# A change to a kernel

A Trainium2 kernel in raw Bass. Each change is traced through the code before it is run; then its result is given, and at the end why.

## The inputs

From the reference program:

~~~python
kernel_name = 'mk_adj_ffn_d2_adj_r2_0c82df'
~~~

The reference program's inputs, by name, type and shape:

~~~text
x: float32 [8, 1024, 128]
adj: int32 [8, 1024, 1024]
L0_gnn_W: float32 [256, 128]
L0_gnn_b: float32 [128]
L0_ffn_Wg: float32 [128, 8]
L0_ffn_bg: float32 [8]
L0_ffn_W1: float32 [8, 128, 512]
L0_ffn_b1: float32 [8, 512]
L0_ffn_W2: float32 [8, 512, 128]
L0_ffn_b2: float32 [8, 128]
L1_gnn_Wq: float32 [128, 128]
L1_gnn_Wk: float32 [128, 128]
L1_gnn_Wv: float32 [128, 128]
L1_gnn_Wo: float32 [128, 128]
L1_gnn_bo: float32 [128]
L1_ffn_router_w1: float32 [128, 64]
L1_ffn_router_b1: float32 [64]
L1_ffn_router_w2: float32 [64, 6]
L1_ffn_router_b2: float32 [6]
L1_ffn_expert_w1: float32 [6, 128, 128]
L1_ffn_expert_b1: float32 [6, 128]
L1_ffn_expert_w2: float32 [6, 128, 128]
L1_ffn_expert_b2: float32 [6, 128]
L1_ffn_expert_w3: float32 [6, 128, 128]
L1_ffn_expert_b3: float32 [6, 128]
~~~

## The kernel

This version passes the check below. Parts that the changes do not touch are left out, as marked.

~~~python
from contextlib import ExitStack
import concourse.bass as bass
from concourse import mybir
F32 = mybir.dt.float32
BF16 = mybir.dt.bfloat16
F16 = mybir.dt.float16
U8 = mybir.dt.uint8
I32 = mybir.dt.int32
U32 = mybir.dt.uint32
ALU = mybir.AluOpType
ACT = mybir.ActivationFunctionType
AX = mybir.AxisListType
GRAPHS, NODES, C = 8, 1024, 128
P = 128
TILES = NODES // P
HALF = 512
HTILES = HALF // P
SLOTS = 25
TOP = 32
ROUNDS = TOP // 8
ROWS = NODES + 1
E0, HID0 = 8, 512
HC = HID0 // P
E1, RH = 6, 64
EP = 8
HEADS, D = 8, 16
PARTS = 3
PAIRS = 6
QPART = [0, 1, 0, 1, 2, 0]
KPART = [0, 0, 1, 1, 0, 2]
SROWS = PAIRS * D
GH = 4
BIG = float(2 ** 30)
LOWEST = -3.0e38
EPS = 1e-5
BLOCKS = 2 * TILES + E0 - 1
PER_GROUP = 4
GROUPS = (BLOCKS + PER_GROUP - 1) // PER_GROUP
Y_GROUP = 2
Y_GROUPS = (BLOCKS + Y_GROUP - 1) // Y_GROUP
WOWN = 4
WRING = WOWN + 2
WCOLS = 2 * HID0
FETCHED = 2
POOLED = FETCHED - 1
ORDER1 = [(hf, e) for hf in range(2) for e in range(E1)]
CLASS_SLOTS = (8, 16)
def group_of(j):
    g = j // Y_GROUP
    return g, j == min(BLOCKS, (g + 1) * Y_GROUP) - 1
# ... lines 51 to 65 left out
def merge(streams, held):
    s, done = [], set()
    heads = [0] * len(streams)
    known = {step for stream in streams for _, step, _ in stream}
    while any(h < len(stream) for h, stream in zip(heads, streams)):
        best = None
        for n, stream in enumerate(streams):
            if heads[n] == len(stream):
                continue
            when, step, after = stream[heads[n]]
            if any(a in known and a not in done for a in after) or best and best[0] <= when:
                continue
            taken = {name: list(held[name]) for name in held}
            for name, key, _ in signals(step):
                if name in BANKS:
                    if len(taken[name]) >= BANKS[name]:
                        before = taken[name][-BANKS[name]]
                        if before in known and before not in done and before != step:
                            break
                    taken[name].append(empties(step, key))
            else:
                best = when, n, step, taken
        _, n, step, taken = best
        heads[n] += 1
        done.add(step)
        for name in held:
            held[name][:] = taken[name][-4:]
        s.append(step)
    return s
def over(begin, end, steps):
    return [(begin + (end - begin) * n / len(steps), step, after) for n, (step, after) in enumerate(steps)]
def chained(times, steps):
    return [(t, step, (steps[n - 1],) if n else ()) for n, (t, step) in enumerate(zip(times, steps))]
def schedule(late, att, unit, near, load):
    n1 = len(ORDER1)
    streams = []
# ... lines 102 to 108 left out
    streams.append([(0.0, k, ()) for k in tail])
# ... lines 110 to 121 left out
        streams.append(over(33, 128, experts) + [(128.0, ("store",), ())])
    rest = []
    if near:
        rest.append([(16.0 * (t - POOLED) + 1.0, ("pmax", t), (("fetch", t),)) for t in range(POOLED, TILES)])
        rest.append([(16.0 * (t - POOLED) - 14.0, ("fetch", t), (("pmax", t - 1),)) for t in range(FETCHED, TILES)])
    if att or not unit:
        streams += rest
    if att:
        scores = []
        for t in range(TILES):
            scores.append((("mask", t), (("load_mask", t),)))
            for h in range(HEADS):
                scores.append((("s", t, h), ()))
                if h == 2 and t + 1 < TILES:
                    scores.append((("load_mask", t + 1), (("mask", t),)))
        streams.append(over(9, 130, scores))
    if unit:
        first = [("xs", 0), ("xs", 1)] + [("wl", j) for j in range(WRING)]
        blocks = [(("xT", 0), (("xs", 0),))]
# ... lines 141 to 155 left out
        streams.append([(0.0, k, ()) for k in first] + over(7, 116, blocks))
    held = {"A": [], "H": [], "Y": []}
    s = merge([k for k in streams if k], held) + [("shift",)]
    streams = []
    if att:
        streams.append(chained((0.1, 1.5), [("mparts",), ("mT",)]))
        values = []
        groups = [(qh, g) for qh in range(2) for g in range(2)]
        for n, (qh, g) in enumerate(groups):
            for kc in range(TILES):
                values.append((("st", qh, g, kc), (("mT",),)))
                if kc == 1 and n > 0:
                    values.append((("fin", *groups[n - 1]), ()))
                if kc == 3 and n == 2:
                    values.append((("proj", 0), ()))
                if kc > 0:
                    values.append((("av", qh, g, kc - 1), ()))
            values.append((("av", qh, g, TILES - 1), ()))
        streams.append(over(5, 118, values))
    if near:
        graphs = chained((0.2, 5, 5.1, 12, 17, 23, 27, 27.1),
                         [("gT",), ("gnn",), ("gnn_add",), ("lnv", 1), ("ln", 1), ("t0",), ("lg0",), ("cha", 0)])
        if not unit:
            graphs.insert(1, (0.3, ("bias",), ()))
        graphs += [(47.0, ("rank",), (("comb",),)), (54.0, ("disp",), ()),
                   (56.0, ("chb", 0), (("comb",),)), (57.0, ("chc", 0), ())]
        streams.append(graphs)
    if unit and att:
# ... lines 184 to 186 left out
                        (75.0, ("next_mask",), ())])
    elif unit:
        s += [("fetch_y",), ("comb",), ("lnv", 2), ("ln", 2), ("qT",), ("qk", 0), ("qk", 1), ("next_mask",),
              ("stack",), ("v",)] + merge(rest, held)
    if load:
        streams.append([(7.0, ("load_x",), (("gT",),)), (19.0, ("lnv", 0), ()), (23.0, ("ln", 0), ()),
                        (28.0, ("store_x",), ())])
# ... lines 194 to 204 left out
        streams.append([(30.0 + 35.0 * t, ("fetch", t), (("find", t), ("store_x",), ("pmax", t - 1)))
                        for t in range(FETCHED)])
        streams.append([(105.0 + 17.0 * t, ("pmax", t), (("fetch", t),)) for t in range(POOLED)])
    s += merge([k for k in streams if k], held)
    if unit and att:
        s += [("stack",), ("v",)]
    if att:
        s += [("fin", 1, 1), ("proj", 1)]
    if load and not near:
        s.append(("load_w",))
    return s
def signals(step):
    k = step[0]
    H = lambda *key: [("H", key, 1)]
    Y = lambda *key: [("Y", key, 1)]
    A = lambda *key: [("A", key, 1)]
# ... lines 221 to 261 left out
        return (H("qk", i, 0) + H("qk", i, 1) + [("q1", ("q1", i, 0), 1), ("q1", ("q1", i, 1), 1),
                ("parts", step, 1), ("pd", step, 16)])
    if k == "stack":
        return [("stack", step, 2 * 16 * PAIRS)]
    if k == "v":
        return H("v", 0) + H("v", 1)
    if k == "t0":
# ... lines 269 to 287 left out
        return H(*step)
    if k == "dn":
        g, last = group_of(step[1])
        return Y("y", g) if last else [("dn", step, 1)]
    if k == "yst":
        return [(f"yst{step[1] % 2}", step, 16)]
    if k == "fetch_y":
# ... lines 295 to 303 left out
    if k == "mparts":
        return [("mp", step, 1)]
    if k == "mT":
        return Y("mT", 0) + Y("mT", 1) + [("ms", step, 16 * PARTS)]
    if k == "st":
        return [("A", (*step, pr), 1) for pr in range(2)]
    if k == "av":
# ... lines 311 to 322 left out
BANKS = {"A": 2, "H": 2, "Y": 2}
class Pass:
    def __init__(self, before, late, att, unit, near, load):
        self.late, self.att, self.unit, self.near, self.load = late, att, unit, near, load
        self.steps = schedule(late, att, unit, near, load)
        self.start = dict(before)
        self.place, self.bank, ring = {}, {}, dict(before["ring"])
        count = {}
        for step in self.steps:
            for name, key, much in signals(step):
                if name in BANKS:
                    n = ring.get(name, 0)
                    ring[name] = n + 1
                    self.bank[key] = f"{name}{n % BANKS[name]}"
                    name = "bank"
                    count[self.bank[key]] = count.get(self.bank[key], 0) + 1
                    self.place[name, key] = count[self.bank[key]]
                else:
                    count[name] = count.get(name, 0) + much
                    self.place[name, key] = count[name]
        self.count = count
        self.ring = ring
    def after(self, times):
        if times > 1:
            assert all((self.ring[n] - self.start["ring"].get(n, 0)) % BANKS[n] == 0 for n in self.ring)
        end = {n: self.start.get(n, 0) + times * c for n, c in self.count.items()}
        return {**self.start, **end, "ring": self.ring}
def graph_kernel(nc, x, adj, gW, gb, Wg, bg, wpack, b1, b2, Wq, Wk, Wv, Wo, bo,
                 rw1, rb1, rw2, rb2, ew1, eb1, ew2, eb2, ew3, eb3, out):
    ctx = ExitStack()
    with ctx:
        def sb(name, shape, dt=F32):
            return ctx.enter_context(nc.sbuf_tensor(name, shape, dt))
        def sem(name):
            return ctx.enter_context(nc.semaphore(name))
        table = nc.dram_tensor("table", (ROWS, C), F32, kind="Internal").ap()
        parts_dram = nc.dram_tensor("parts_dram", (2, PARTS, P, NODES), BF16, kind="Internal").ap()
        sorted_x = nc.dram_tensor("sorted_x", (BLOCKS * P, C), F32, kind="Internal").ap()
        sorted_y = nc.dram_tensor("sorted_y", (BLOCKS * P, C), F32, kind="Internal").ap()
# ... lines 362 to 367 left out
        rows_y = sb("rows_y", [P, 2, PER_GROUP * C])
        picked_y = rows_cols[:, :].rearrange("p (j c) -> p j c", c=C)
        xn2 = picked_y[:, 0:TILES, :]
        XQ = picked_y[:, TILES:2 * TILES, :]
        CT = rows_y[:, 0, :]
        ctxn = rows_y[:, 1, :].rearrange("p (t c) -> p t c", c=C)
        Wat_sb = sb("Wat_sb", [P, 4, C])
        rw1_sb = sb("rw1_sb", [P, RH])
        rw2_sb = sb("rw2_sb", [RH, E1])
# ... lines 377 to 422 left out
        G = sb("G", [P, 2, CLASS_SLOTS[0], C])
# ... lines 424 to 430 left out
        XT = sb("XT", [P, NODES])
        XT2 = sb("XT2", [P, NODES])
        XB = sb("XB", [P, NODES])
        st = sb("st", [P, TILES, 6])
        mvs, sds, sqs, rstds = ([sb(f"{name}{i}", [P, TILES, *more]) for i in range(4)]
                                for name, more in (("mv", (2,)), ("sd", ()), ("sq", ()), ("rstd", ())))
        lg = sb("lg", [P, TILES, EP])
# ... lines 438 to 448 left out
        WT = sb("WT", [2 * TILES * EP, P])
# ... lines 450 to 454 left out
        HB = sb("HB", [P, 2, HC, HALF])
        adjm = sb("adjm", [P, NODES], I32)
        drop = sb("drop", [P, TILES])
        mask = sb("mask", [P, TILES, NODES], BF16)
        QS = sb("QS", [P, HEADS, NODES], BF16)
        KS = sb("KS", [P, HEADS, NODES], BF16)
        VS = sb("VS", [P, TILES, HEADS * (D + 1) + 32 - (D + 1)])
        VH = VS[:, :, 0:HEADS * (D + 1)].rearrange("p t (h e) -> p t h e", e=D + 1)
        parts = sb("parts", [P, PARTS, NODES], BF16)
        junk = parts[:, 0, :]
        MX = sb("MX", [P, HEADS, TILES])
        mrest = sb("mrest", [P, HEADS * TILES])
        mparts = sb("mparts", [P, PARTS, P], BF16)
        mT = sb("mT", [P, PARTS, P], BF16)
        rden = sb("rden", [P, HTILES, GH])
        XF = XT2
        rest = tmp
# ... lines 472 to 475 left out
        ring_banks = {
            "A": [ctx.enter_context(nc.psum_tensor(f"PA{i}", [P, NODES], F32)) for i in range(2)],
            "H": [ctx.enter_context(nc.psum_tensor(f"PH{i}", [P, HALF], F32)) for i in range(2)],
            "Y": [ctx.enter_context(nc.psum_tensor(f"PY{i}", [P, HALF], F32)) for i in range(2)],
# ... lines 480 to 488 left out
        s_slot = sem("weight_slot_given_up")
        s_bt = sem("bias_columns_copied")
        S = {name: sem(words) for name, words in {
# ... lines 492 to 495 left out
            "adjm": "mask_adjacency_loaded", "adjmf": "mask_adjacency_used",
            "idx": "slot_indices_ready", "gat0": "neighbours_fetched0", "gat1": "neighbours_fetched1",
            "dg": "degree_excess_ready", "cat": "degree_class_ready", "aggr": "aggregate_ready", "q1": "first_part_ready",
            "parts": "parts_ready", "pd": "parts_stored", "stack": "stacks_loaded",
            "dl": "router_input_ready", "ed": "router_exp_ready", "wts": "expert_weights_ready",
            "pk": "picks_ready", "tt": "column_sums_copied", "pos": "places_ready", "bb": "block_biases_ready", "dsp": "rows_dispatched",
            "xs0": "sorted_rows_loaded0", "xs1": "sorted_rows_loaded1", "dn": "block_done",
            "wl0": "block_weights_loaded0", "wl1": "block_weights_loaded1", "wl2": "block_weights_loaded2",
            "wl3": "block_weights_loaded3", "wl4": "block_weights_loaded4", "wl5": "block_weights_loaded5",
            "yst0": "block_rows_stored0", "yst1": "block_rows_stored1", "gy": "expert_rows_fetched", "cmb": "experts_joined",
            "mp": "max_parts_ready", "ms": "max_rows_stacked", "out": "stored"}.items()}
        state = {n: 1 for n in free} | {"out": 16, "ring": {}}
        passes = []
        for g in range(-3, GRAPHS + 1):
# ... lines 510 to 515 left out
        def over_passes(eng, body):
            for g, ps in passes:
                if g == 1:
                    with eng.Fori(0, GRAPHS - 4) as turn:
                        body(ps, turn, turn + 1)
                else:
                    body(ps, 0, g)
        def reached(ps, turn, name, key=None):
            here = ps.place[name, key] if key is not None else 0
            return turn * ps.count.get(name, 0) + (ps.start.get(name, 0) + here)
        def at(ps, turn, name, key=None):
            return S[name], reached(ps, turn, name, key)
        def tile_in(ps, turn, t):
            return at(ps, turn, f"adj{t % 2}", ("load_adj", t))
        def psum(ps, key):
            return ring_banks[ps.bank[key][0]][int(ps.bank[key][1])]
        def ring_place(ps, turn, key):
            name = ps.bank[key]
            return name, turn * ps.count[name] + (ps.start[name] + ps.place["bank", key])
        def is_free(ps, turn, key):
            name, v = ring_place(ps, turn, key)
            return free[name], v - 1
        def is_taken(ps, turn, key):
            name, v = ring_place(ps, turn, key)
            return free[name], v
        def is_full(ps, turn, key):
            name, v = ring_place(ps, turn, key)
            return full[name], v - 1
        def filled(ps, key):
            return full[ps.bank[key]], 1
        def emptied(ps, key):
            return free[ps.bank[key]], 1
        x_v = x.rearrange("b (t p) c -> b p t c", p=P)
        adj_v = adj.rearrange("b (t p) m -> b t p m", p=P)
# ... lines 550 to 552 left out
        parts_v = parts_dram.rearrange("s k (h d) n -> s k d h n", d=D)
# ... lines 554 to 556 left out
        def held_by(eng, pad, pool=False):
            if pool:
                eng.tensor_tensor(pad[0:1, 0:1], pad[0:1, 1:2], pad[0:1, 2:3], ALU.add)
                eng.drain()
            else:
                eng.memset(pad[0:1, 0:1], 0.0)
# ... lines 563 to 579 left out
        N_LOADS = 16 * (len(loads) + len(late_loads))
        N_CONST = 11
        @block.sync
        def _(sp):
# ... lines 584 to 587 left out
            def body(ps, turn, b):
                for step in ps.steps:
# ... lines 590 to 633 left out
                    elif kind == "load_adj":
# ... lines 635 to 637 left out
                        elif ps.near:
                            sp.wait_ge(*at(ps, turn, "adjf"))
                        sp.dma_start(adj_sb[:, t % 2, :], adj_v[b + 3, t, :, :]).then_inc(S[f"adj{t % 2}"], 16)
                    elif kind == "load_mask":
                        t = step[1]
                        sp.wait_ge(*at(ps, turn, "adjmf", ("mask", t - 1)))
                        sp.dma_start(adjm[:, :], adj_v[b, t, :, :]).then_inc(S["adjm"], 16)
                    elif kind == "next_mask":
                        if ps.att:
                            sp.wait_ge(*at(ps, turn, "adjmf", ("mask", TILES - 1)))
                        sp.dma_start(adjm[:, :], adj_v[b + 1, 0, :, :]).then_inc(S["adjm"], 16)
                    elif kind == "qk":
                        i = step[1]
                        sp.wait_ge(*at(ps, turn, "parts", step))
                        sp.dma_start(parts_dram[i, :, :, :].rearrange("k p n -> p k n"),
                                     parts[:, :, :]).then_inc(S["pd"], 16)
                    elif kind == "stack":
                        sp.wait_ge(*at(ps, turn, "pd", ("qk", 1)))
                        if ps.att:
                            sp.sem_inc(s_slot, 1)
                            sp.wait_ge(*is_full(ps, turn, ("st", 1, 1, TILES - 1, 1)))
                        stacks = [(i, stack, j, k) for i, (stack, which) in enumerate(((QS, QPART), (KS, KPART)))
                                  for j, k in enumerate(which)]
                        for n, (i, stack, j, k) in enumerate(stacks):
                            if ps.att and n == len(stacks) - 1:
                                sp.wait_ge(*is_full(ps, turn, ("av", 1, 1)))
                            sp.dma_start(stack[D * j:D * j + D, :, :],
                                         parts_v[i, k, :, :, :]).then_inc(S["stack"], 16)
                    elif kind == "mT":
                        sp.wait_ge(*is_taken(ps, turn, ("mT", 1)))
                        for k in range(PARTS):
                            sp.dma_start(QS[SROWS + k:SROWS + k + 1, :, :].rearrange("o h n -> o (h n)"),
                                         mT[0:HEADS * TILES, k, :]).then_inc(S["ms"], 16)
                    elif kind == "store":
                        sp.wait_ge(*is_taken(ps, turn, ("y1", len(ORDER1) - 1)))
                        sp.dma_start(out_v[b - 1, :, :, :], res_f[:, :, :]).then_inc(S["out"], 16)
            over_passes(sp, body)
# ... lines 675 to 714 left out
                def fetch(s, times=1):
                    pool.indirect_dma_start(
                        G[:, t % 2, s, :] if s < few else G_more[:, s - few, :], None, table,
                        bass.IndirectOffsetOnAxis(slot_idx[:, t, s:s + 1], axis=0),
                        bounds_check=ROWS - 1, oob_is_err=False).then_inc(S[f"gat{t % 2}"], 16 * times)
# ... lines 720 to 764 left out
        def _(dve):
            def settle(ins):
                dve.drain()
                return ins
            def moments(ps, turn, i):
                if i == 0:
                    dve.wait_ge(*at(ps, turn, "xin", ("load_x",)))
                src, mv, sd = (xn0, res_n, res_m, res_f)[i], mvs[i], sds[i]
                for t in range(TILES):
                    dve.bn_stats(st[:, t, :], src[:, t, :])
                dve.drain()
                for t in range(TILES):
                    dve.bn_aggr(mv[:, t, :], st[:, t, :])
                dve.drain()
                settle(dve.tensor_scalar(sd[:, :], mv[:, :, 1], EPS, None, ALU.add).then_inc(S["var"], 1))
# ... lines 780 to 830 left out
                def most(slots):
                    if slots == SLOTS:
                        settle(dve.tensor_tensor(G_more[:, 0:8, :], G_more[:, 0:8, :], G_more[:, 8:16, :], ALU.max))
                    if slots > few:
                        settle(dve.tensor_tensor(g[:, :, :], g[:, :, :], G_more[:, 0:8, :], ALU.max))
                    settle(dve.tensor_tensor(g[:, 0:4, :], g[:, 0:4, :], g[:, 4:8, :], ALU.max))
                    settle(dve.tensor_tensor(g[:, 0:2, :], g[:, 0:2, :], g[:, 2:4, :], ALU.max))
                    if slots == SLOTS:
                        settle(dve.tensor_tensor(g[:, 0, :], g[:, 0, :], G_more[:, 16, :], ALU.max))
                    settle(dve.scalar_tensor_tensor(out=agg[:, t, :], in0=g[:, 0, :], scalar=floor[:, t:t + 1],
                                                    in1=g[:, 1, :], op0=ALU.max, op1=ALU.max))
# ... lines 842 to 945 left out
            def join_experts(ps, turn, step):
                dve.wait_ge(*at(ps, turn, "gy", ("fetch_y",)))
                held_by(dve, dve_pad)
                for i in range(2):
                    for t in range(TILES):
                        ins = dve.scalar_tensor_tensor(out=res_m[:, t, :], in0=picked_y[:, i * TILES + t, :],
                                                       scalar=kept_w[:, i, t:t + 1], in1=res_m[:, t, :],
                                                       op0=ALU.mult, op1=ALU.add)
                    if i == 1:
                        ins.then_inc(S["cmb"], 1)
                    dve.drain()
# ... lines 957 to 999 left out
            def split_parts(ps, turn, i):
                for hf in range(2):
                    cols = half[hf]
                    key = ("qk", i, hf)
                    dve.wait_ge(*at(ps, turn, "q1", ("q1", i, hf)))
                    ins = dve.tensor_tensor(rest[:, :], psum(ps, key)[:, :], parts[:, 0, cols], ALU.subtract)
                    ins.then_inc(*emptied(ps, key))
                    dve.drain()
                    settle(dve.tensor_copy(parts[:, 1, cols], rest[:, :]))
                    ins = dve.tensor_tensor(parts[:, 2, cols], rest[:, :], parts[:, 1, cols], ALU.subtract)
                    if hf == 1:
                        ins.then_inc(S["parts"], 1)
                    dve.drain()
# ... lines 1013 to 1038 left out
            def body(ps, turn, b):
                for step in ps.steps:
# ... lines 1041 to 1047 left out
                        settle(dve.tensor_copy(bias_T[:, :], ring_banks["Y"][0][:, 0:P]).then_inc(s_bt, 1))
# ... lines 1049 to 1081 left out
                        split_parts(ps, turn, step[1])
                    elif kind == "mask":
                        t = step[1]
                        dve.wait_ge(*at(ps, turn, "adjm", ("load_mask", t) if t >= 1 else None))
                        settle(dve.tensor_scalar(mask[:, t, :], adjm[:, :], 0, drop[:, t:t + 1],
                                                 ALU.is_le, ALU.mult).then_inc(S["adjmf"], 1))
                    elif kind == "s":
                        _, t, h = step
                        dve.wait_ge(*is_full(ps, turn, step))
                        if (t, h) == (0, 0):
                            held_by(dve, dve_pad[:, 1:2])
                            dve.wait_ge(*at(ps, turn, "stack"))
                        held_by(dve, dve_pad)
                        ins = dve.tensor_tensor_reduce(out=junk, in0=psum(ps, step)[:, :], in1=mask[:, t, :],
                                                       scale=1.0, scalar=LOWEST, op0=ALU.add, op1=ALU.max,
                                                       accum_out=MX[:, h, t:t + 1])
                        ins.then_inc(*emptied(ps, step))
                        dve.drain()
                    elif kind == "mparts":
                        mx = MX[:, :, :].rearrange("p h t -> p (h t)")
                        settle(dve.tensor_scalar(mrest[:, :], mx, -1.0, None, ALU.mult))
                        for k in range(PARTS):
                            ins = dve.tensor_copy(mparts[:, k, 0:HEADS * TILES], mrest[:, :])
                            if k == PARTS - 1:
                                ins.then_inc(S["mp"], 1)
                            dve.drain()
                            if k < PARTS - 1:
                                settle(dve.tensor_tensor(mrest[:, :], mrest[:, :],
                                                         mparts[:, k, 0:HEADS * TILES], ALU.subtract))
                    elif kind == "mT":
                        for part, (lo, hi) in enumerate(((0, 2), (2, PARTS))):
                            key = ("mT", part)
                            dve.wait_ge(*is_full(ps, turn, key))
                            ins = dve.tensor_copy(mT[:, lo:hi, :].rearrange("p k n -> p (k n)"),
                                                  psum(ps, key)[:, :].bitcast(BF16)[:, 0:(hi - lo) * P])
                            ins.then_inc(*emptied(ps, key))
                        dve.drain()
                    elif kind == "fin":
                        _, qh, g = step
                        key = ("av", qh, g)
                        if (qh, g) == (0, 0) and ps.unit:
                            for i in (Y_GROUPS - 2, Y_GROUPS - 1):
                                dve.wait_ge(*at(ps, turn, f"yst{i % 2}", ("yst", i)))
                                held_by(dve, dve_pad)
                                dve.drain()
                        dve.wait_ge(*is_full(ps, turn, key))
                        dve.tensor_copy(CT[:, :], psum(ps, key)[:, :]).then_inc(*emptied(ps, key))
                        dve.drain()
                        key = ("ctx", qh, g)
                        dve.wait_ge(*is_full(ps, turn, key))
                        c4 = psum(ps, key)[:, :].rearrange("p (q h d) -> p q h d", h=GH, d=32)
                        settle(dve.reciprocal(rden[:, :, :], c4[:, :, :, D]))
                        cn = ctxn[:, :, g * GH * D:(g + 1) * GH * D].rearrange("p q (h d) -> p q h d", d=D)
                        ins = dve.tensor_tensor(cn, c4[:, :, :, 0:D],
                                                rden[:, :, :].unsqueeze(3).to_broadcast([P, HTILES, GH, D]), ALU.mult)
                        ins.then_inc(*emptied(ps, key))
                        dve.drain()
                    elif kind == "proj":
                        qh = step[1]
                        key = ("proj", qh)
                        dve.wait_ge(*is_full(ps, turn, key))
                        y = psum(ps, key)[:, :].rearrange("p (t c) -> p t c", c=C)
                        ins = dve.tensor_tensor(res_b[:, htiles[qh], :], res_b[:, htiles[qh], :], y, ALU.add)
# ... lines 1145 to 1151 left out
            def copy_out(dst, ps, turn, key):
                act.wait_ge(*is_full(ps, turn, key))
                act.activation(dst, psum(ps, key)[:, 0:HALF], ACT.Copy).then_inc(*emptied(ps, key))
# ... lines 1155 to 1263 left out
        def _(pe):
            def transposes(ps, turn, key, src, hf):
                pe.wait_ge(*is_free(ps, turn, key))
                for tt in range(HTILES):
                    ins = pe.transpose(psum(ps, key)[:, tt * P:(tt + 1) * P], src[:, hf * HTILES + tt, :], ident[:, :])
                ins.then_inc(*filled(ps, key))
            def rows_times(ps, turn, key, srcT, hf, weight):
                pe.wait_ge(*is_free(ps, turn, key))
                for tt in range(HTILES):
                    t = hf * HTILES + tt
                    ins = pe.matmul(psum(ps, key)[:, tt * C:(tt + 1) * C], srcT[:, t * P:(t + 1) * P], weight,
                                    start=True, stop=True)
                ins.then_inc(*filled(ps, key))
            def body(ps, turn, b):
                for step in ps.steps:
# ... lines 1279 to 1390 left out
                    elif kind == "dn":
# ... lines 1392 to 1404 left out
                        else:
                            ins.then_inc(S["dn"], 1)
                    elif kind == "s":
                        _, t, h = step
                        if (t, h) == (0, 0):
                            pe.wait_ge(*at(ps, turn, "stack"))
                        pe.wait_ge(*is_free(ps, turn, step))
                        for hf in range(2):
                            ins = pe.matmul(psum(ps, step)[:, half[hf]], QS[0:SROWS, h, t * P:(t + 1) * P],
                                            KS[0:SROWS, h, half[hf]], start=True, stop=True)
                        ins.then_inc(*filled(ps, step))
                    elif kind == "mT":
                        pe.wait_ge(*at(ps, turn, "mp", ("mparts",)))
                        for part, (lo, hi) in enumerate(((0, 2), (2, PARTS))):
                            key = ("mT", part)
                            pe.wait_ge(*is_free(ps, turn, key))
                            for k in range(lo, hi):
                                ins = pe.transpose(psum(ps, key)[:, :].bitcast(BF16)[:, (k - lo) * P:(k - lo + 1) * P],
                                                   mparts[:, k, :], identb[:, :])
                            ins.then_inc(*filled(ps, key))
                    elif kind == "st":
                        _, qh, g, kc = step
                        if (qh, g, kc) == (0, 0, 0):
                            pe.wait_ge(*at(ps, turn, "ms", ("mT",)))
                        for pr in range(2):
                            key = (*step, pr)
                            pe.wait_ge(*is_free(ps, turn, key))
# ... lines 1432 to 1453 left out
                    elif kind == "fin":
                        _, qh, g = step
                        pe.wait_ge(*is_taken(ps, turn, ("av", qh, g)))
                        key = ("ctx", qh, g)
                        pe.wait_ge(*is_free(ps, turn, key))
# ... lines 1459 to 1462 left out
                    elif kind == "proj":
                        qh = step[1]
                        pe.wait_ge(*is_taken(ps, turn, ("ctx", qh, 0)))
                        pe.wait_ge(*is_taken(ps, turn, ("ctx", qh, 1)))
                        transposes(ps, turn, ("ctxT", qh), ctxn, 0)
                        pe.wait_ge(*is_taken(ps, turn, ("ctxT", qh)))
                        rows_times(ps, turn, ("proj", qh), XB, qh, Wat_sb[:, 3, :])
                    elif kind == "t1":
# ... lines 1471 to 1473 left out
                    elif kind == "r1":
                        for hf in range(2):
                            pe.wait_ge(*is_taken(ps, turn, ("t1", hf)))
                            key = ("r1", hf)
                            pe.wait_ge(*is_free(ps, turn, key))
# ... lines 1479 to 1511 left out
_INS = ['x', 'adj', 'L0_gnn_W', 'L0_gnn_b', 'L0_ffn_Wg', 'L0_ffn_bg', 'L0_ffn_W1', 'L0_ffn_b1', 'L0_ffn_W2',
# ... lines 1513 to 1515 left out
def kernel(**inputs):
# ... lines 1517 to 1521 left out
    for name in _INS:
# ... lines 1523 to 1533 left out
        args.append(nc.dram_tensor(f"in_{name}", a.shape, mybir.dt.from_np(a.dtype), kind="ExternalInput").ap())
    out = nc.dram_tensor("out_x", (GRAPHS, NODES, C), F32, kind="ExternalOutput").ap()
# ... lines 1536 to 1539 left out
~~~

## The check

Each version is built for the chip and then run in the instruction-level simulator with its race detector on. The run must end, and the outputs must be finite and agree with the reference within bounds. A version can fail by a data race, a semaphore race, a deadlock, NaN or inf, wrong values, a read of memory that it has not written, or a refusal by the build. The simulator fills memory that was never written with NaN and refuses most reads of bytes that still belong to an earlier tile.

## Change 1, to the kernel above

~~~diff
--- before.py
+++ after.py
@@ -43,6 +43,7 @@
 WCOLS = 2 * HID0
 FETCHED = 2
 POOLED = FETCHED - 1
+LEAD = 3
 ORDER1 = [(hf, e) for hf in range(2) for e in range(E1)]
 CLASS_SLOTS = (8, 16)
 def group_of(j):
@@ -122,19 +123,27 @@
         streams.append(over(33, 128, experts) + [(128.0, ("store",), ())])
     rest = []
     if near:
-        rest.append([(16.0 * (t - POOLED) + 1.0, ("pmax", t), (("fetch", t),)) for t in range(POOLED, TILES)])
+        rest.append([(16.0 * (t - POOLED) + 1.0, ("pmax", t), (("fetch", t),) if t >= FETCHED else ()) for t in range(POOLED, TILES)])
         rest.append([(16.0 * (t - POOLED) - 14.0, ("fetch", t), (("pmax", t - 1),)) for t in range(FETCHED, TILES)])
     if att or not unit:
         streams += rest
-    if att:
-        scores = []
-        for t in range(TILES):
+    scores = []
+    for turn in range(TILES + LEAD):
+        t = turn
+        if t < TILES:
             scores.append((("mask", t), (("load_mask", t),)))
-            for h in range(HEADS):
+            for h in range(GH):
                 scores.append((("s", t, h), ()))
                 if h == 2 and t + 1 < TILES:
                     scores.append((("load_mask", t + 1), (("mask", t),)))
-        streams.append(over(9, 130, scores))
+            if t == TILES - 1:
+                scores += [(("mparts", 0), ()), (("mT", 0), ())]
+        t = turn - LEAD
+        if t >= 0:
+            scores += [(("s", t, h), ()) for h in range(GH, HEADS)]
+    scores += [(("mparts", 1), ()), (("mT", 1), ())]
+    if att and late:
+        streams.append(over(4, 130, scores))
     if unit:
         first = [("xs", 0), ("xs", 1)] + [("wl", j) for j in range(WRING)]
         blocks = [(("xT", 0), (("xs", 0),))]
@@ -158,25 +167,27 @@
     s = merge([k for k in streams if k], held) + [("shift",)]
     streams = []
     if att:
-        streams.append(chained((0.1, 1.5), [("mparts",), ("mT",)]))
         values = []
-        groups = [(qh, g) for qh in range(2) for g in range(2)]
+        groups = [(qh, g) for g in range(2) for qh in range(2)]
         for n, (qh, g) in enumerate(groups):
             for kc in range(TILES):
-                values.append((("st", qh, g, kc), (("mT",),)))
+                values.append((("st", qh, g, kc), ()))
                 if kc == 1 and n > 0:
                     values.append((("fin", *groups[n - 1]), ()))
-                if kc == 3 and n == 2:
+                if kc == 3 and n == 3:
                     values.append((("proj", 0), ()))
+                if kc == 4 and n == 2 and unit:
+                    values.append((("stack", 0), (("qk", 1),)))
                 if kc > 0:
                     values.append((("av", qh, g, kc - 1), ()))
             values.append((("av", qh, g, TILES - 1), ()))
-        streams.append(over(5, 118, values))
+        streams.append(over(1, 114, values))
     if near:
         graphs = chained((0.2, 5, 5.1, 12, 17, 23, 27, 27.1),
                          [("gT",), ("gnn",), ("gnn_add",), ("lnv", 1), ("ln", 1), ("t0",), ("lg0",), ("cha", 0)])
         if not unit:
             graphs.insert(1, (0.3, ("bias",), ()))
+        graphs[0] = (0.2, ("gT",), (("pmax", TILES - 1),))
         graphs += [(47.0, ("rank",), (("comb",),)), (54.0, ("disp",), ()),
                    (56.0, ("chb", 0), (("comb",),)), (57.0, ("chc", 0), ())]
         streams.append(graphs)
@@ -187,7 +198,8 @@
                         (75.0, ("next_mask",), ())])
     elif unit:
         s += [("fetch_y",), ("comb",), ("lnv", 2), ("ln", 2), ("qT",), ("qk", 0), ("qk", 1), ("next_mask",),
-              ("stack",), ("v",)] + merge(rest, held)
+              ("stack", 0), ("stack", 1), ("v",)]
+        early = rest + [over(1, 130, scores)]
     if load:
         streams.append([(7.0, ("load_x",), (("gT",),)), (19.0, ("lnv", 0), ()), (23.0, ("ln", 0), ()),
                         (28.0, ("store_x",), ())])
@@ -205,9 +217,11 @@
         streams.append([(30.0 + 35.0 * t, ("fetch", t), (("find", t), ("store_x",), ("pmax", t - 1)))
                         for t in range(FETCHED)])
         streams.append([(105.0 + 17.0 * t, ("pmax", t), (("fetch", t),)) for t in range(POOLED)])
+    if unit and not att:
+        streams = early + [[(when + 125.0, step, after) for when, step, after in stream] for stream in streams]
     s += merge([k for k in streams if k], held)
     if unit and att:
-        s += [("stack",), ("v",)]
+        s += [("stack", 1), ("v",)]
     if att:
         s += [("fin", 1, 1), ("proj", 1)]
     if load and not near:
@@ -262,7 +276,7 @@
         return (H("qk", i, 0) + H("qk", i, 1) + [("q1", ("q1", i, 0), 1), ("q1", ("q1", i, 1), 1),
                 ("parts", step, 1), ("pd", step, 16)])
     if k == "stack":
-        return [("stack", step, 2 * 16 * PAIRS)]
+        return [(f"stack{step[1]}", step, 2 * 16 * PAIRS)]
     if k == "v":
         return H("v", 0) + H("v", 1)
     if k == "t0":
@@ -288,7 +302,7 @@
         return H(*step)
     if k == "dn":
         g, last = group_of(step[1])
-        return Y("y", g) if last else [("dn", step, 1)]
+        return (Y("y", g) if step[1] % Y_GROUP == 0 else []) + ([] if last else [("dn", step, 1)])
     if k == "yst":
         return [(f"yst{step[1] % 2}", step, 16)]
     if k == "fetch_y":
@@ -304,7 +318,7 @@
     if k == "mparts":
         return [("mp", step, 1)]
     if k == "mT":
-        return Y("mT", 0) + Y("mT", 1) + [("ms", step, 16 * PARTS)]
+        return Y("mT", step[1], 0) + Y("mT", step[1], 1) + [(f"ms{step[1]}", step, 16 * PARTS)]
     if k == "st":
         return [("A", (*step, pr), 1) for pr in range(2)]
     if k == "av":
@@ -325,6 +339,7 @@
     def __init__(self, before, late, att, unit, near, load):
         self.late, self.att, self.unit, self.near, self.load = late, att, unit, near, load
         self.steps = schedule(late, att, unit, near, load)
+        self.scored = ("mask", 0) in self.steps
         self.start = dict(before)
         self.place, self.bank, ring = {}, {}, dict(before["ring"])
         count = {}
@@ -370,7 +385,6 @@
         xn2 = picked_y[:, 0:TILES, :]
         XQ = picked_y[:, TILES:2 * TILES, :]
         CT = rows_y[:, 0, :]
-        ctxn = rows_y[:, 1, :].rearrange("p (t c) -> p t c", c=C)
         Wat_sb = sb("Wat_sb", [P, 4, C])
         rw1_sb = sb("rw1_sb", [P, RH])
         rw2_sb = sb("rw2_sb", [RH, E1])
@@ -431,6 +445,7 @@
         XT = sb("XT", [P, NODES])
         XT2 = sb("XT2", [P, NODES])
         XB = sb("XB", [P, NODES])
+        ctxn = [half_of.rearrange("p (t c) -> p t c", c=C) for half_of in (rows_y[:, 1, :], XB[:, HALF:NODES])]
         st = sb("st", [P, TILES, 6])
         mvs, sds, sqs, rstds = ([sb(f"{name}{i}", [P, TILES, *more]) for i in range(4)]
                                 for name, more in (("mv", (2,)), ("sd", ()), ("sq", ()), ("rstd", ())))
@@ -496,14 +511,14 @@
             "adjm": "mask_adjacency_loaded", "adjmf": "mask_adjacency_used",
             "idx": "slot_indices_ready", "gat0": "neighbours_fetched0", "gat1": "neighbours_fetched1",
             "dg": "degree_excess_ready", "cat": "degree_class_ready", "aggr": "aggregate_ready", "q1": "first_part_ready",
-            "parts": "parts_ready", "pd": "parts_stored", "stack": "stacks_loaded",
+            "parts": "parts_ready", "pd": "parts_stored", "stack0": "stacks_loaded0", "stack1": "stacks_loaded1",
             "dl": "router_input_ready", "ed": "router_exp_ready", "wts": "expert_weights_ready",
             "pk": "picks_ready", "tt": "column_sums_copied", "pos": "places_ready", "bb": "block_biases_ready", "dsp": "rows_dispatched",
             "xs0": "sorted_rows_loaded0", "xs1": "sorted_rows_loaded1", "dn": "block_done",
             "wl0": "block_weights_loaded0", "wl1": "block_weights_loaded1", "wl2": "block_weights_loaded2",
             "wl3": "block_weights_loaded3", "wl4": "block_weights_loaded4", "wl5": "block_weights_loaded5",
             "yst0": "block_rows_stored0", "yst1": "block_rows_stored1", "gy": "expert_rows_fetched", "cmb": "experts_joined",
-            "mp": "max_parts_ready", "ms": "max_rows_stacked", "out": "stored"}.items()}
+            "mp": "max_parts_ready", "ms0": "max_rows_stacked0", "ms1": "max_rows_stacked1", "out": "stored"}.items()}
         state = {n: 1 for n in free} | {"out": 16, "ring": {}}
         passes = []
         for g in range(-3, GRAPHS + 1):
@@ -641,10 +656,10 @@
                     elif kind == "load_mask":
                         t = step[1]
                         sp.wait_ge(*at(ps, turn, "adjmf", ("mask", t - 1)))
-                        sp.dma_start(adjm[:, :], adj_v[b, t, :, :]).then_inc(S["adjm"], 16)
+                        sp.dma_start(adjm[:, :], adj_v[b if ps.att else b + 1, t, :, :]).then_inc(S["adjm"], 16)
                     elif kind == "next_mask":
                         if ps.att:
-                            sp.wait_ge(*at(ps, turn, "adjmf", ("mask", TILES - 1)))
+                            sp.wait_ge(*at(ps, turn, "adjmf", ("mask", TILES - 1) if ps.scored else None))
                         sp.dma_start(adjm[:, :], adj_v[b + 1, 0, :, :]).then_inc(S["adjm"], 16)
                     elif kind == "qk":
                         i = step[1]
@@ -652,22 +667,27 @@
                         sp.dma_start(parts_dram[i, :, :, :].rearrange("k p n -> p k n"),
                                      parts[:, :, :]).then_inc(S["pd"], 16)
                     elif kind == "stack":
-                        sp.wait_ge(*at(ps, turn, "pd", ("qk", 1)))
+                        g = step[1]
+                        heads = slice(g * GH, (g + 1) * GH)
+                        if g == 0:
+                            sp.wait_ge(*at(ps, turn, "pd", ("qk", 1)))
                         if ps.att:
-                            sp.sem_inc(s_slot, 1)
-                            sp.wait_ge(*is_full(ps, turn, ("st", 1, 1, TILES - 1, 1)))
+                            if g == 0:
+                                sp.sem_inc(s_slot, 1)
+                            sp.wait_ge(*is_full(ps, turn, ("st", 1, g, TILES - 1, 1)))
                         stacks = [(i, stack, j, k) for i, (stack, which) in enumerate(((QS, QPART), (KS, KPART)))
                                   for j, k in enumerate(which)]
                         for n, (i, stack, j, k) in enumerate(stacks):
-                            if ps.att and n == len(stacks) - 1:
+                            if ps.att and g == 1 and n == len(stacks) - 1:
                                 sp.wait_ge(*is_full(ps, turn, ("av", 1, 1)))
-                            sp.dma_start(stack[D * j:D * j + D, :, :],
-                                         parts_v[i, k, :, :, :]).then_inc(S["stack"], 16)
+                            sp.dma_start(stack[D * j:D * j + D, heads, :],
+                                         parts_v[i, k, :, heads, :]).then_inc(S[f"stack{g}"], 16)
                     elif kind == "mT":
-                        sp.wait_ge(*is_taken(ps, turn, ("mT", 1)))
+                        g = step[1]
+                        sp.wait_ge(*is_taken(ps, turn, ("mT", g, 1)))
                         for k in range(PARTS):
-                            sp.dma_start(QS[SROWS + k:SROWS + k + 1, :, :].rearrange("o h n -> o (h n)"),
-                                         mT[0:HEADS * TILES, k, :]).then_inc(S["ms"], 16)
+                            sp.dma_start(QS[SROWS + k:SROWS + k + 1, g * GH:(g + 1) * GH, :].rearrange("o h n -> o (h n)"),
+                                         mT[g * GH * TILES:(g + 1) * GH * TILES, k, :]).then_inc(S[f"ms{g}"], 16)
                     elif kind == "store":
                         sp.wait_ge(*is_taken(ps, turn, ("y1", len(ORDER1) - 1)))
                         sp.dma_start(out_v[b - 1, :, :, :], res_f[:, :, :]).then_inc(S["out"], 16)
@@ -1082,7 +1102,7 @@
                         split_parts(ps, turn, step[1])
                     elif kind == "mask":
                         t = step[1]
-                        dve.wait_ge(*at(ps, turn, "adjm", ("load_mask", t) if t >= 1 else None))
+                        dve.wait_ge(*at(ps, turn, "adjm", ("load_mask", t) if t >= 1 else None if ps.att else ("next_mask",)))
                         settle(dve.tensor_scalar(mask[:, t, :], adjm[:, :], 0, drop[:, t:t + 1],
                                                  ALU.is_le, ALU.mult).then_inc(S["adjmf"], 1))
                     elif kind == "s":
@@ -1090,7 +1110,7 @@
                         dve.wait_ge(*is_full(ps, turn, step))
                         if (t, h) == (0, 0):
                             held_by(dve, dve_pad[:, 1:2])
-                            dve.wait_ge(*at(ps, turn, "stack"))
+                            dve.wait_ge(*at(ps, turn, "stack0", None if ps.att else ("stack", 0)))
                         held_by(dve, dve_pad)
                         ins = dve.tensor_tensor_reduce(out=junk, in0=psum(ps, step)[:, :], in1=mask[:, t, :],
                                                        scale=1.0, scalar=LOWEST, op0=ALU.add, op1=ALU.max,
@@ -1098,22 +1118,25 @@
                         ins.then_inc(*emptied(ps, step))
                         dve.drain()
                     elif kind == "mparts":
+                        g = step[1]
+                        mine = slice(g * GH * TILES, (g + 1) * GH * TILES)
                         mx = MX[:, :, :].rearrange("p h t -> p (h t)")
-                        settle(dve.tensor_scalar(mrest[:, :], mx, -1.0, None, ALU.mult))
+                        settle(dve.tensor_scalar(mrest[:, mine], mx[:, mine], -1.0, None, ALU.mult))
                         for k in range(PARTS):
-                            ins = dve.tensor_copy(mparts[:, k, 0:HEADS * TILES], mrest[:, :])
+                            ins = dve.tensor_copy(mparts[:, k, mine], mrest[:, mine])
                             if k == PARTS - 1:
                                 ins.then_inc(S["mp"], 1)
                             dve.drain()
                             if k < PARTS - 1:
-                                settle(dve.tensor_tensor(mrest[:, :], mrest[:, :],
-                                                         mparts[:, k, 0:HEADS * TILES], ALU.subtract))
+                                settle(dve.tensor_tensor(mrest[:, mine], mrest[:, mine], mparts[:, k, mine], ALU.subtract))
                     elif kind == "mT":
+                        g = step[1]
+                        mine = slice(g * GH * TILES, (g + 1) * GH * TILES)
                         for part, (lo, hi) in enumerate(((0, 2), (2, PARTS))):
-                            key = ("mT", part)
+                            key = ("mT", g, part)
                             dve.wait_ge(*is_full(ps, turn, key))
-                            ins = dve.tensor_copy(mT[:, lo:hi, :].rearrange("p k n -> p (k n)"),
-                                                  psum(ps, key)[:, :].bitcast(BF16)[:, 0:(hi - lo) * P])
+                            ins = dve.tensor_copy(mT[mine, lo:hi, :].rearrange("p k n -> p (k n)"),
+                                                  psum(ps, key)[mine, :].bitcast(BF16)[:, 0:(hi - lo) * P])
                             ins.then_inc(*emptied(ps, key))
                         dve.drain()
                     elif kind == "fin":
@@ -1131,7 +1154,7 @@
                         dve.wait_ge(*is_full(ps, turn, key))
                         c4 = psum(ps, key)[:, :].rearrange("p (q h d) -> p q h d", h=GH, d=32)
                         settle(dve.reciprocal(rden[:, :, :], c4[:, :, :, D]))
-                        cn = ctxn[:, :, g * GH * D:(g + 1) * GH * D].rearrange("p q (h d) -> p q h d", d=D)
+                        cn = ctxn[qh][:, :, g * GH * D:(g + 1) * GH * D].rearrange("p q (h d) -> p q h d", d=D)
                         ins = dve.tensor_tensor(cn, c4[:, :, :, 0:D],
                                                 rden[:, :, :].unsqueeze(3).to_broadcast([P, HTILES, GH, D]), ALU.mult)
                         ins.then_inc(*emptied(ps, key))
@@ -1406,17 +1429,18 @@
                             ins.then_inc(S["dn"], 1)
                     elif kind == "s":
                         _, t, h = step
-                        if (t, h) == (0, 0):
-                            pe.wait_ge(*at(ps, turn, "stack"))
+                        if t == 0 and h % GH == 0:
+                            pe.wait_ge(*at(ps, turn, f"stack{h // GH}", None if ps.att else ("stack", h // GH)))
                         pe.wait_ge(*is_free(ps, turn, step))
                         for hf in range(2):
                             ins = pe.matmul(psum(ps, step)[:, half[hf]], QS[0:SROWS, h, t * P:(t + 1) * P],
                                             KS[0:SROWS, h, half[hf]], start=True, stop=True)
                         ins.then_inc(*filled(ps, step))
                     elif kind == "mT":
-                        pe.wait_ge(*at(ps, turn, "mp", ("mparts",)))
+                        g = step[1]
+                        pe.wait_ge(*at(ps, turn, "mp", ("mparts", g)))
                         for part, (lo, hi) in enumerate(((0, 2), (2, PARTS))):
-                            key = ("mT", part)
+                            key = ("mT", g, part)
                             pe.wait_ge(*is_free(ps, turn, key))
                             for k in range(lo, hi):
                                 ins = pe.transpose(psum(ps, key)[:, :].bitcast(BF16)[:, (k - lo) * P:(k - lo + 1) * P],
@@ -1424,8 +1448,8 @@
                             ins.then_inc(*filled(ps, key))
                     elif kind == "st":
                         _, qh, g, kc = step
-                        if (qh, g, kc) == (0, 0, 0):
-                            pe.wait_ge(*at(ps, turn, "ms", ("mT",)))
+                        if (qh, kc) == (0, 0):
+                            pe.wait_ge(*at(ps, turn, f"ms{g}", ("mT", g) if ps.scored else None))
                         for pr in range(2):
                             key = (*step, pr)
                             pe.wait_ge(*is_free(ps, turn, key))
@@ -1464,7 +1488,7 @@
                         qh = step[1]
                         pe.wait_ge(*is_taken(ps, turn, ("ctx", qh, 0)))
                         pe.wait_ge(*is_taken(ps, turn, ("ctx", qh, 1)))
-                        transposes(ps, turn, ("ctxT", qh), ctxn, 0)
+                        transposes(ps, turn, ("ctxT", qh), ctxn[qh], 0)
                         pe.wait_ge(*is_taken(ps, turn, ("ctxT", qh)))
                         rows_times(ps, turn, ("proj", qh), XB, qh, Wat_sb[:, 3, :])
                     elif kind == "t1":
~~~

### Trace

1. Hunks in order.
 - `LEAD = 3` is a schedule constant.
 - `schedule`, first half: `pmax` drops its fetch dependency for t < 2. Scores split into heads 0-3 and 4-7, the second lagging three turns, with `mparts`/`mT` per half. They run only under `att and late`.
 - `schedule`, second half: groups go g-major, `("stack", 0)` moves inside the values, and `gT` follows `pmax` 7.
 - `unit and not att`: scores move into this pass, and the other streams shift by 125.
 - `signals`: `stack0/1`, `ms0/1`, four Y keys for mT, and `("y", g)` claimed at a group's first `dn`.
 - `Pass.scored`; `ctxn` becomes two buffers, `rows_y[:, 1, :]` and `XB[:, 512:1024]`.
 - SP, DVE and PE bodies take the half g and pick semaphore baselines by `ps.att` or `ps.scored`.

2. Which pass scores which graph? The flag table is left out. From the indices, att works on b, `next_mask` loads `b + 1`, and `store` writes `b - 1`. Only a unit pass without att can directly precede the first att pass, so it scores graph b+1 with `adj_v[b if ps.att else b + 1, t]`. The first att pass, not late, then has no scores. If late passes start one after att, as `out_v[b - 1]` suggests, every graph is scored once.

3. Mask loads. In the unit-only pass `next_mask` precedes the scores in `s`, so adjm gets 16 for tile 0. `mask` 0 waits `("next_mask",)`; `load_mask` 1 waits adjmf of `mask` 0; `mask` 1 waits its own load; `load_mask` 7 waits `mask` 6. In the unscored att pass, `next_mask` waits `adjmf` with `None`, the pass start, which already includes all eight masks. In scored passes it waits `mask` 7. No load overwrites a tile still being read. `drop` is presumably moved at `shift`; that body is left out. The new place is after that pass's `shift` and the old one before the next, so both see it between the same two shifts.

4. Stack counts. Each `("stack", g)` issues 12 DMAs of 16, total 192 = `2 * 16 * PAIRS`, on its own semaphore. PE waits at h=0 and h=4 for t=0. With LEAD 3, h=4 of t=0 comes on turn 3, with `stack1` checked there. In att passes both use the pass start; in the unit-only pass they use the steps already in `s`. Waits are for full totals, as the Trainium skill's DMA page requires for "all data landed".

5. Can stack 0 overwrite rows that `st` still reads? The order is (0,0), (1,0), (0,1), (1,1). Stack 0 stands at n=2, kc=4 and waits `is_full(("st", 1, 0, 7, 1))`, the last g=0 score. Later `st` steps belong to g=1, heads 4-7, and the DMA touches `heads` 0-3. The matmul operands of `st` are in left-out lines; its max rows are loaded per head half. Stack 1 waits `("st", 1, 1, 7, 1)`, and its final DMA waits the last `av`. The pd wait sits only on g=0, but SP passes it earlier in its own stream. The `s_slot` increment still happens once, after pd.

6. `parts_dram` reuse: could a later `qk` store overtake stack 1 reads? PE waits `stack1` before h=4; DVE waits those scores; the next `split_parts` follows on DVE, and SP waits its `parts`. In the unscored pass the same chain was completed one pass earlier. `junk` in `parts[:, 0, :]` is also written only after `stack0`, which follows pd. Ordered.

7. Max rows: `GH * TILES` = 32, so `mine` is 0:32 and 32:64. DVE copies PSUM partitions 0-31 or 32-63 to the same partitions of mT, both legal quadrant starts. Each DMA moves 32 x 128 = 4096 elements into 4 x 1024. DVE cannot start `mparts` 1 before its `mT` 0 waited for the transposes, so the PE read of all of mparts does not race.

8. Does the first `mT` 0 read unwritten columns? `pe.transpose(..., mparts[:, k, :], ...)` reads 128 columns while only 0:32 have been written by then. The passing code wrote 0:64, transposed all 128 columns and copied all 128 output partitions, so some earlier initialisation exists, but its line is left out. Whether it covers 32:64 is not shown. A whole-tile clear closes it. Output partitions beyond `mine` are not copied. This stays an open risk, not a finding.

9. Semaphores for `st`: PE waits `ms0` at (0,0,0) and `ms1` at (0,1,0), each 48. In scored passes the place is this pass's `("mT", g)`; in the unscored pass it is the start value, from the pass before. Correct totals. The rows of `QS` 96-98 are rewritten after PE transposes that follow all older `st` in PE order.

10. Y ring. mT now takes four places rather than two, still even for the loop assertion. BLOCKS = 23 gives 12 groups: j=0 claims y0 and signals `dn`; j=1 signals neither; j=22 is first and last, so it claims y11 and signals no `dn`. Thus 12 Y keys and 11 `dn` counts, as before. Claiming at the first block matches the moment at which PE must take the bank, important now that `mT` shares this merge.
 Could `mT` fall between j=0 and j=1 and deadlock? Its second key would need the bank of the open group; `merge` refuses it if `empties` names the finishing step. `empties` is left out, so this rests on that line; with a consumer step after the last `dn` it closes.

11. Context buffers. fin(0,0) and fin(0,1) fill `ctxn[0]`; the latter is at n=3, kc=1, before `proj` 0 at kc=3. fin(1,0) fills `XB[:, 512:1024]` while `proj` 0 uses columns 0:512. For `proj` 1, PE transposes the upper half to PSUM before the copy overwrites it. Another live user of XB's upper half? The old `proj` 0 already overwrote XB[:, 0:512] before the final `v`, so qT's result does not live there. DVE's preceding psum waits place older PE reads before the write. The first fin still waits for both `yst` stores.

12. Unit-only merge: does `pmax` 1 wait for the later `fetch` 1 of the same name? The new condition drops that edge for t=1. Then fetch 2 follows pmax 1, up to pmax 7 at time 97; the next `find`/`fetch` streams are shifted past 125. The chain always has a ready head, so old slots are consumed first. `gT` additionally follows `pmax` 7. No cycle appears; score steps wait only for earlier masks.

13. Weighing: no certain fault emerges. The riskiest new access is the transpose of mparts before columns 32:64 are written, not closed by a printed line; next is Y bank interleaving, guarded by `before in known and before not in done`. The riskiest QS overwrite is closed by `is_full(ps, turn, ("st", 1, g, TILES - 1, 1))`. The forecast is a pass, with those hidden lines as the doubt.

Verdict before the run: it passes the check (chance of passing: 68 in 100).

### Result

The version passed the check.

## Why change 1 passed

A near version failed with a semaphore race:

~~~text
SemaphoreRace: SP (I-2672) increments semaphore 168:max_rows_stacked from 720 to 736 and is not ordered after PE (I-26830)'s wait for it >= 720, which can be met by SP (I-2666) (incremented it to 688), SP (I-2667) (incremented it to 704), SP (I-2668) (incremented it to 720) and also by SP (I-2667) (incremented it to 704), SP (I-2668) (incremented it to 720) and this update: on hardware the wait may pass after either.
~~~

From that version to this one (the hunks that bear on the fault; 2 others are left out):

~~~diff
--- before.py
+++ after.py
@@ -319,5 +319,5 @@
         return [("mp", step, 1)]
     if k == "mT":
-        return Y("mT", step[1], 0) + Y("mT", step[1], 1) + [("ms", step, 16 * PARTS)]
+        return Y("mT", step[1], 0) + Y("mT", step[1], 1) + [(f"ms{step[1]}", step, 16 * PARTS)]
     if k == "st":
         return [("A", (*step, pr), 1) for pr in range(2)]
@@ -519,5 +519,5 @@
             "wl3": "block_weights_loaded3", "wl4": "block_weights_loaded4", "wl5": "block_weights_loaded5",
             "yst0": "block_rows_stored0", "yst1": "block_rows_stored1", "gy": "expert_rows_fetched", "cmb": "experts_joined",
-            "mp": "max_parts_ready", "ms": "max_rows_stacked", "out": "stored"}.items()}
+            "mp": "max_parts_ready", "ms0": "max_rows_stacked0", "ms1": "max_rows_stacked1", "out": "stored"}.items()}
         state = {n: 1 for n in free} | {"out": 16, "ring": {}}
         passes = []
@@ -688,5 +688,5 @@
                         for k in range(PARTS):
                             sp.dma_start(QS[SROWS + k:SROWS + k + 1, g * GH:(g + 1) * GH, :].rearrange("o h n -> o (h n)"),
-                                         mT[g * GH * TILES:(g + 1) * GH * TILES, k, :]).then_inc(S["ms"], 16)
+                                         mT[g * GH * TILES:(g + 1) * GH * TILES, k, :]).then_inc(S[f"ms{g}"], 16)
                     elif kind == "store":
                         sp.wait_ge(*is_taken(ps, turn, ("y1", len(ORDER1) - 1)))
@@ -1450,5 +1450,5 @@
                         _, qh, g, kc = step
                         if (qh, kc) == (0, 0):
-                            pe.wait_ge(*at(ps, turn, "ms", ("mT", g) if ps.scored else None))
+                            pe.wait_ge(*at(ps, turn, f"ms{g}", ("mT", g) if ps.scored else None))
                         for pr in range(2):
                             key = (*step, pr)
~~~

Splitting the max rows into halves leaves two groups of three DMAs in flight, and PE must wait for the first group alone. That is where it could most easily break.

Per graph the near version raised one `ms` by 6 × 16 = 96. Its wait of 720 = 7 × 96 + 48, the first half of the eighth graph. I-2666 to I-2668 take it from 672 to 720; I-2672 then adds 16. In a scored pass both `mT` steps precede the `st` steps, so PE has already done the second half's transposes when it waits. In the eighth graph's pass nothing makes SP hold the second half's DMAs until that wait has passed, or until the first half's increments have arrived. I-2667, I-2668 and I-2672 can therefore supply the 48 with I-2666 still unlanded. I-2672 is likely the first DMA of half 1.

The rule, from the message and the Trainium skill's DMA page: completions are not ordered across DMAs, so in-flight groups waited for separately need separate semaphores, unless the later group's increments are ordered after the earlier group's wait, or after the increments which that wait counts. Here `.then_inc(S[f"ms{g}"], 16)` and `f"ms{g}"` in the PE wait keep the halves apart. Each target is then that semaphore's whole total so far. The next graph's increment comes after PE transposes that follow the wait.

On a chip. No chip run of this version is shown, and a pass in the simulator leaves that open.

The trace in hindsight. The forecast was right, and step 9 reached the wait that matters, but only partly: it accepted "Correct totals". The near version's 720 was a correct total too; what matters is that increments of the other half cannot fill it. The trace never asked why `ms` was split.

Step 12 is false in "score steps wait only for earlier masks": `(("s", t, h), ())` names no prerequisite, and `("mask", t)` names `("load_mask", t)`. Step 3's "In scored passes it waits `mask` 7" holds only with att: in the scored unit-only pass `if ps.att:` skips that wait, and `next_mask` comes before the masks.

Recounted and sound: 192 per stack, 4096 elements, 23 blocks, 12 Y keys, 11 `dn` counts, time 97.

Steps 2, 3, 8, 10 and 11 rest partly on left-out lines: pass flags, `drop`, the first fill of `mparts`, `empties`, and XB's other users. The pass settles step 10's doubt about deadlock for this check.

To carry over. When one DMA group is split into halves that are waited for separately, check whether the later half's increments are ordered after the earlier half's wait, or after the increments which that wait counts; if after neither, a correct total on a shared semaphore is not enough, and each half needs its own.
